# A change to a kernel

A Trainium2 kernel in Tile for eight cores. Each change is traced through the code before it is run; then its result is given, and at the end why.

## The inputs

From the reference program:

~~~python
kernel_name = 'mk_macaron_d1_jaxref_r4_fe6fb5'
~~~

The reference program's inputs, by name, type and shape, before any split over the cores:

~~~text
L0_attn_u: bfloat16 [2, 1024, 512]
L0_attn_W_in: bfloat16 [2320, 512]
L0_attn_conv_w: bfloat16 [1280, 1, 4]
L0_attn_conv_b: bfloat16 [1280]
L0_attn_dt_bias: bfloat16 [16]
L0_attn_A_log: bfloat16 [16]
L0_attn_D: bfloat16 [16]
L0_attn_norm_w: bfloat16 [1024]
L0_attn_W_out: bfloat16 [512, 1024]
L0_ffn_W_router: bfloat16 [512, 8]
L0_ffn_We_gate: bfloat16 [8, 512, 352]
L0_ffn_We_up: bfloat16 [8, 512, 352]
L0_ffn_We_down: bfloat16 [8, 352, 512]
L0_ffn_Ws_gate: bfloat16 [512, 704]
L0_ffn_Ws_up: bfloat16 [512, 704]
L0_ffn_Ws_down: bfloat16 [704, 512]
~~~

## The kernel

This version passes the check below. Parts that the changes do not touch are left out, as marked.

~~~python
import contextlib
import numpy as np
import ml_dtypes
import concourse.bass as bass
import concourse.tile as tile
from concourse import mybir
from concourse.replica_groups import get_cc_xor_peer_info
F32 = mybir.dt.float32
BF = mybir.dt.bfloat16
I32 = mybir.dt.int32
AF = mybir.ActivationFunctionType
OP = mybir.AluOpType
AX = mybir.AxisListType
NE, DE, DS, D = 8, 352, 704, 512
HALO = 4
CAP = 96
EC = 3
T1 = 256 + HALO
GROUPS = [list(range(8))]
def input_shard_spec():
    return {}
def kernel(tc, ins, outs):
    nc = tc.nc
    out = outs[0]
    u = ins["L0_attn_u"][:, :, :].rearrange("b s d -> (b s) d")
    W_in, W_out = ins["L0_attn_W_in"], ins["L0_attn_W_out"]
    P = 128
    i = np.arange(P)
    eye_d = nc.inline_tensor(np.eye(P).astype(ml_dtypes.bfloat16), name="eye")
    NH = NE * HALO
    cst = np.zeros((P, NH + 3 * P), np.float32)
    cst[CAP:CAP + HALO, 0:NH] = np.tile(np.eye(HALO), (1, NE))
    cst[:, NH:NH + CAP] = i[None, :CAP] + 1.0
    cst[:, NH + CAP:NH + 128] = 1000.0
    cst[:, NH + 128:NH + 256] = (i[:, None] > i[None, :])
    cst[:, NH + 256:NH + 384] = (i[:, None] <= i[None, :])
    cst_d = nc.inline_tensor(cst.astype(ml_dtypes.bfloat16), name="cst")
    msk = np.zeros((8 * P, 6), np.float32)
    for r in range(8):
        q = r % 4
        msk[r * P:(r + 1) * P, 0] = 0.0 if q == 0 else 1.0
        for k in range(3):
            msk[r * P:(r + 1) * P, 1 + k] = 1.0 if k < q else 0.0
        msk[r * P:(r + 1) * P, 4] = i < 64
        msk[r * P:(r + 1) * P, 5] = i >= 64
    msk_d = nc.inline_tensor(msk, name="msk")
    pid = nc.partition_id()
    with tc.sbuf_pool(name="w", bufs=1) as W, \
            tc.sbuf_pool(name="a", bufs=1) as A, \
            tc.psum_pool(name="ps", bufs=4) as PS:
        def wk(shape, dt=F32):
            return PS.tile(shape, dt, tag="wk", name="wk")
        def acc(shape, dt=F32):
            return PS.tile(shape, dt, tag="acc", name="acc")
        def warm(n):
            pw_ = wk([P, P])
            for _ in range(n):
                tc.keep_in_program_order(nc.tensor.matmul(pw_[:], lhsT=ident, rhs=ident, start=True, stop=True))
        stage = contextlib.ExitStack()
        L2 = stage.enter_context(tc.sbuf_pool(name="l2", bufs=1))
        f1s = contextlib.ExitStack()
        F1 = f1s.enter_context(tc.sbuf_pool(name="f1", bufs=1))
        H1 = f1s.enter_context(tc.sbuf_pool(name="h1", bufs=3))
        wr = W.tile([P, 4, NE], BF, name="wr")
        x_h = F1.tile([P, D], BF, name="x_h")
        nc.vector.memset(x_h[:], 0.0)
        x_m = F1.tile([P, 2, D], BF, name="x_m")
        id_t = W.tile([P, 3 * P], BF, name="id_t")
        cb_t = W.tile([P, NH + 5 * P], BF, name="cb_t")
        nc.scalar.dma_start(out=id_t[:, 0:P], in_=eye_d[:, :])
        nc.scalar.dma_start(out=cb_t[:, 0:NH + 3 * P], in_=cst_d[:, :])
        for c in range(2):
            nc.sync.dma_start(out=x_m[:, c, :], in_=u[bass.ds(pid * 256 + c * P, P), :])
        nc.sync.dma_start(out=x_h[0:HALO, :], in_=u[bass.ds((pid * 256 + 2048 - HALO) % 2048, HALO), :])
        nc.sync.dma_start(out=wr[:], in_=ins["L0_ffn_W_router"][:, :].rearrange("(k p) e -> p k e", p=P))
        ident, ident0, ident2 = id_t[:, 0:P], id_t[:, 0:2 * P], id_t[:, 2 * P:]
        hslot, slots = cb_t[0:CAP + HALO, 0:NH], cb_t[:, NH:NH + CAP + HALO]
        sgt, tri, trio = (cb_t[:, NH + a0 * P:NH + a1 * P] for a0, a1 in ((1, 2), (2, 3), (2, 4)))
        ones, onesd = cb_t[:, NH + 3 * P:NH + 4 * P], cb_t[:, NH + 4 * P:]
        nc.gpsimd.memset(ones, 1.0)
        nc.gpsimd.memset(onesd, 1.0 / D)
        nc.gpsimd.memset(id_t[:, P:2 * P], 0.0)
        nc.gpsimd.tensor_scalar_mul(ident2, ident, 2.0)
        sg = W.tile([P, 4, 6 * P], BF, name="sg")
        su = W.tile([P, 4, 6 * P], BF, name="su")
        sd = W.tile([P, 6, D], BF, name="sd")
        eg = W.tile([P, 4, NE * DE + 32], BF, name="eg")
        eu = W.tile([P, 4, NE * DE + 32], BF, name="eu")
        ed = W.tile([P, NE * EC, D], BF, name="ed")
        nc.vector.memset(eg[:, :, NE * DE:], 0.0)
        nc.gpsimd.memset(sg[:, :, DS:], 0.0)
        nc.gpsimd.memset(su[:, :, DS:], 0.0)
        nc.gpsimd.memset(sd[64:, 5, :], 0.0)
        nc.vector.memset(eu[:, :, NE * DE:], 0.0)
        wsg = ins["L0_ffn_Ws_gate"][:, :].rearrange("(k p) h -> p k h", p=P)
        wsu = ins["L0_ffn_Ws_up"][:, :].rearrange("(k p) h -> p k h", p=P)
        for a0, a1 in ((0, 256), (256, DS)):
            nc.sync.dma_start(out=sg[:, :, a0:a1], in_=wsg[:, :, a0:a1])
            nc.sync.dma_start(out=su[:, :, a0:a1], in_=wsu[:, :, a0:a1])
        wsd = ins["L0_ffn_Ws_down"]
        nc.sync.dma_start(out=sd[:, 0:5, :], in_=wsd[0:640, :].rearrange("(m p) d -> p m d", p=P))
        nc.sync.dma_start(out=sd[0:64, 5, :], in_=wsd[640:704, :])
        weg, weu = ins["L0_ffn_We_gate"], ins["L0_ffn_We_up"]
        wed = ins["L0_ffn_We_down"]
        winT = W.tile([P, 4, 2320], BF, name="winT")
        woT = W.tile([P, 8, D], BF, name="woT")
        mk = W.tile([P, 6], F32, name="mk")
        cw = W.tile([P, 10, 4], BF, name="cw")
        cbias = W.tile([P, 10], BF, name="cbias")
        nw = W.tile([P, 8], BF, name="nw")
        hp = W.tile([1, 48], BF, name="hp")
        for e in range(NE):
            nc.sync.dma_start(out=eg[:, :, e * DE:(e + 1) * DE], in_=weg[e].rearrange("(k p) h -> p k h", p=P))
            nc.sync.dma_start(out=eu[:, :, e * DE:(e + 1) * DE], in_=weu[e].rearrange("(k p) h -> p k h", p=P))
            nc.sync.dma_start(out=ed[:, e * EC:e * EC + 2, :], in_=wed[e, 0:256, :].rearrange("(m p) d -> p m d", p=P))
            nc.sync.dma_start(out=ed[0:96, e * EC + 2, :], in_=wed[e, 256:352, :])
            if e == 1:
                nc.sync.dma_start(out=mk[:], in_=msk_d[bass.ds(pid * P, P), :])
                nc.sync.dma_start(out=cw[:], in_=ins["L0_attn_conv_w"][:, :, :].rearrange("(k p) o t -> p k (o t)", p=P))
                nc.sync.dma_start(out=cbias[:], in_=ins["L0_attn_conv_b"][:].rearrange("(k p) -> p k", p=P))
                nc.sync.dma_start(out=nw[:], in_=ins["L0_attn_norm_w"][:].rearrange("(k p) -> p k", p=P))
                for j, nm in enumerate(("L0_attn_dt_bias", "L0_attn_A_log", "L0_attn_D")):
                    nc.sync.dma_start(out=hp[:, j * 16:(j + 1) * 16], in_=ins[nm][:].rearrange("(o k) -> o k", o=1))
        for r0, r1 in ((1024, 2320), (0, 1024)):
            nc.sync.dma_start_transpose(out=winT[:, :, r0:r1], in_=W_in[r0:r1, :])
        nc.sync.dma_start_transpose(out=woT[:], in_=W_out[:, :])
        cs = W.tile([P, NE], F32, name="cs")
        nhalf = W.tile([P, 4], F32, name="nhalf")
        nc.vector.memset(nhalf[:], -0.5)
        phase = {"load": None, "acts": []}
        def nosync(later, earlier):
            tc.add_manual_dep(later.ins, earlier.ins.name,
                              mybir.DependencyInfo(mybir.DependencyClass.NoSync, mybir.DependencyReason.DATA), reason="table set")
        def tset(name):
            ld = nc.scalar.preload_act_table_set(name)
            for a_ in phase["acts"]:
                nosync(ld, a_)
            phase["load"], phase["acts"] = ld, []
        def act(*args, **kw):
            a_ = nc.scalar.activation(*args, **kw)
            nosync(a_, phase["load"])
            phase["acts"].append(a_)
            return a_
        SILU, EXPS = "silu_and_others", "natural_log_exp_and_others"
        tset(SILU)
        def rsqrt_pow(dst, src, n):
            return nc.gpsimd.tensor_tensor(dst, src, nhalf[:src.shape[0], :n], OP.pow)
        def route(F, lg, n, tag, cmb, mask=None, half=None):
            top = F.tile([P, n, 8], F32, name="top_" + tag)
            sel = F.tile([P, n, NE], F32, name="sel_" + tag)
            two = F.tile([P, n, 8], F32, name="two_" + tag)
            nc.vector.memset(two[:], -3.0e38)
            for j in range(n):
                nc.vector.max(top[:, j, :], lg[:, j, :])
            ex = F.tile([P, n, NE], F32, name="ex_" + tag)
            nc.vector.tensor_tensor(ex[:], lg[:], top[:, :, 0:1].to_broadcast([P, n, NE]), OP.subtract)
            th = F.tile([P, n, NE], F32, name="th_" + tag)
            if half is None:
                act(th[:], ex[:], AF.Tanh, scale=0.5)
            for j in range(0 if half is None else n):
                act(th[:, j, :], ex[:, j, :], AF.Tanh, scale=half[:, j:j + 1])
            yield
            nc.vector.tensor_copy(two[:, :, 0:2], top[:, :, 0:2])
            for j in range(n):
                nc.vector.match_replace(sel[:, j, :], two[:, j, :], lg[:, j, :], -3.0e38)
            nc.vector.tensor_tensor(sel[:], sel[:], lg[:], OP.not_equal)
            if mask is not None:
                nc.vector.tensor_copy(mask[:], sel[:, 0:2, :])
            yield
            nc.vector.tensor_scalar(ex[:], th[:], -1.0, 1.0, OP.mult, OP.add)
            nc.vector.reciprocal(ex[:], ex[:])
            nc.vector.scalar_tensor_tensor(ex[:], th[:], 1.0, ex[:], OP.add, OP.mult)
            sm = F.tile([P, n], F32, name="sm_" + tag)
            nc.vector.tensor_reduce(sm[:], ex[:], AX.X, OP.add)
            yield
            nc.vector.reciprocal(sm[:], sm[:])
            nc.vector.tensor_tensor(sel[:], sel[:], ex[:], OP.mult)
            nl = cmb.shape[3]
            wb = sm[:, :].unsqueeze(2).to_broadcast([P, n, NE])
            if nl == 1:
                nc.vector.tensor_tensor(cmb[:, :, :, 0], sel[:], wb, OP.mult)
            else:
                nc.vector.tensor_tensor(sel[:], sel[:], wb, OP.mult)
                nc.vector.tensor_copy(cmb[:, :, :, 0], sel[:])
                nc.vector.tensor_tensor(cmb[:, :, :, 1], sel[:], cmb[:, :, :, 0], OP.subtract)
            yield
        hselw = W.tile([HALO, CAP + HALO], BF, name="hselw")
        nc.vector.memset(hselw[:], 0.0)
        nc.vector.tensor_copy(hselw[:, CAP:], ident[:HALO, :HALO])
        hsel = hselw[:]
        class Moe:
            def __init__(self, F, H, halo, xn, xT, cmb, sdt, tag, nb=3):
                self.nb = nb
                self.F, self.H, self.halo, self.xn, self.xT, self.cmb, self.sdt = F, H, halo, xn, xT, cmb, sdt
                self.w = w = CAP + halo
                self.msk = F.tile([P, 2, NE], BF, name="msk" + tag)
                self.q = F.tile([P, 2, NE], BF, name="q" + tag)
                self.G = [F.tile([P, NE, w], BF, name=f"G{c}" + tag) for c in range(2)]
                self.S = F.tile([w, NE, halo + 256], BF, name="S" + tag)
                self.gate = F.tile([w, NE], F32, name="gate" + tag)
                self.xg = F.tile([P, 4, NE, w], BF, name="xg" + tag)
                self.m1 = F.tile([1, 1], F32, name="m1" + tag)
                self.flag = F.tile([1, 1], I32, name="flag" + tag)
                if halo:
                    for k in range(4):
                        nc.vector.tensor_copy(self.xg[:, k, :, CAP:], xT[:, k, 0:halo].unsqueeze(1).to_broadcast([P, NE, halo]))
                    nc.vector.tensor_copy(self.S[:, :, 0:halo], hslot.rearrange("p (e t) -> p e t", e=NE))
            def place(self):
                msk, w = self.msk, self.w
                pq = wk([P, 3, NE])
                nc.tensor.matmul(pq[:, 0, :], lhsT=tri, rhs=msk[:, 0, :], start=True, stop=True)
                nc.tensor.matmul(pq[:, 1, :], lhsT=ones, rhs=msk[:, 0, :], start=True, stop=False)
                nc.tensor.matmul(pq[:, 1, :], lhsT=tri, rhs=msk[:, 1, :], start=False, stop=True)
                for c in range(2):
                    nc.tensor.matmul(pq[:, 2, :], lhsT=ones, rhs=msk[:, c, :], start=c == 0, stop=c == 1)
                nc.vector.tensor_tensor(self.q[:], pq[:, 0:2, :], msk[:], OP.mult)
                self.hot(0)
                nc.vector.tensor_reduce(self.m1[:], pq[0:1, 2, :], AX.X, OP.max)
                nc.vector.tensor_scalar(self.flag[:], self.m1[:], float(CAP), None, OP.is_gt)
            def hot(self, hf):
                es, w = slice(4 * hf, 4 * hf + 4), self.w
                for c in range(2):
                    nc.vector.tensor_tensor(self.G[c][:, es], slots[:, :w].unsqueeze(1).to_broadcast([P, 4, w]),
                                            self.q[:, c, es].unsqueeze(2).to_broadcast([P, 4, w]), OP.is_equal)
            def gather(self, hf):
                es = slice(4 * hf, 4 * hf + 4)
                for k in range(4):
                    px_ = wk([P, 4, self.w])
                    for c in range(2):
                        nc.tensor.matmul(px_[:].rearrange("p e s -> p (e s)"), lhsT=self.xn[c][:, k * P:(k + 1) * P],
                                         rhs=self.G[c][:, es, :].rearrange("p e s -> p (e s)"), start=c == 0, stop=c == 1)
                    if k % 2:
                        nc.vector.tensor_copy(self.xg[:, k, es, 0:CAP], px_[:, :, 0:CAP])
                    else:
                        nc.scalar.copy(self.xg[:, k, es, 0:CAP], px_[:, :, 0:CAP])
                if hf == 0 and self.halo:
                    self.hot(1)
            def gates(self):
                nl = self.cmb.shape[3]
                pg_ = wk([self.w, NE, nl])
                if self.halo:
                    nc.tensor.matmul(pg_[:].rearrange("p e l -> p (e l)"), lhsT=hsel, rhs=self.cmb[:HALO, 2].rearrange("p e l -> p (e l)"),
                                     start=True, stop=False)
                for e in range(NE):
                    for c in range(2):
                        nc.tensor.matmul(pg_[:, e, :], lhsT=self.G[c][:, e, :], rhs=self.cmb[:, c, e, :],
                                         start=c == 0 and not self.halo, stop=c == 1 and (not self.halo or e == NE - 1))
                if nl == 1:
                    nc.vector.tensor_copy(self.gate[:], pg_[:, :, 0])
                else:
                    nc.vector.tensor_reduce(self.gate[:], pg_[:], AX.X, OP.add)
            def sT(self, hf):
                pt = wk([self.w, 4, 2, P], BF)
                for e in range(4):
                    for c in range(2):
                        nc.tensor.transpose(pt[:, e, c, :], self.G[c][:, 4 * hf + e, :], ident)
                nc.scalar.copy(self.S[:, 4 * hf:4 * hf + 4, self.halo:], pt[:].rearrange("p e c t -> p e (c t)"))
            def ups(self, e, exact):
# ... lines 259 to 264 left out
                s_ = self.H.tile([P, EC, self.w], self.sdt, tag="es", name="es")
                h_ = self.H.tile([P, EC, self.w], BF, tag="eh", name="eh")
# ... lines 267 to 270 left out
            def downs(self, e, h_):
                py = wk([self.w, D])
                for j in range(EC):
                    w_ = min(P, DE - j * P)
                    self.pin = nc.tensor.matmul(py[:], lhsT=h_[:w_, j, :], rhs=ed[:w_, e * EC + j, :], start=j == 0, stop=j == EC - 1)
                y_ = self.H.tile([self.w, D], BF, tag="ey", bufs=self.nb, name="ey")
                nc.scalar.mul(y_[:], py[:], self.gate[:, e:e + 1])
                return y_
            def overflow(self, add):
                F, H = self.F, self.H
                rv = nc.values_load(self.flag[:], min_val=0, max_val=1)
                with tc.If(rv != 0):
                    go = F.tile([P, 2, NE], F32, name="go")
                    gs = F.tile([P, 2, NE], F32, name="gs")
# ... lines 285 to 287 left out
                    with tc.For_i(0, NE, 1) as e:
                        ho = []
                        for j in range(EC):
# ... lines 291 to 296 left out
                            s_ = H.tile([P, 256], self.sdt, tag="os", bufs=1, name="os")
                            h_ = H.tile([P, 256], BF, tag=f"oh{j}", bufs=1, name="oh")
# ... lines 299 to 325 left out
                def prev():
                    ys[e] = self.downs(e, hs.pop(e))
                    scat(e - 2, ys.pop(e - 2))
                    scat(e - 1, ys.pop(e - 1))
                return prev, lambda: scat(e, ys.pop(e))
        chunks = []
        for m in range(6):
            w_ = P
            chunks.append((sg, su, m * P, w_, sd[:w_, m, :], []))
        for m in range(NE * EC):
            e, j = divmod(m, EC)
            w_ = min(P, DE - j * P)
            chunks.append((eg, eu, e * DE + j * P, w_, ed[:w_, m, :], [(0, w_, e)]))
        NCH = len(chunks)
        def ffn(H, xT, T, cbr, seq, down, hdt, late_ok=False, keep=False, depth=1):
            pend = []
            for item in seq:
                if callable(item):
                    item()
                    continue
                ci, (a0, a1) = item
                g_, u_, c0, w_, dw, segs = chunks[ci]
                n = a1 - a0
                pg, pu = wk([P, n]), wk([P, n])
                for k in range(4):
                    nc.tensor.matmul(pg[:w_, :], lhsT=g_[:, k, c0:c0 + w_], rhs=xT[:, k, a0:a1], start=k == 0, stop=k == 3)
                for k in range(4):
                    nc.tensor.matmul(pu[:w_, :], lhsT=u_[:, k, c0:c0 + w_], rhs=xT[:, k, a0:a1], start=k == 0, stop=k == 3)
                if late_ok and a0 == P:
                    h_ = H.tile([P, P], BF, tag=f"hl{ci}", bufs=1, name="s_")
                else:
                    h_ = H.tile([P, T], hdt if segs else BF, tag="s" if segs else "h2", name="s_")
                act(h_[:w_, :n], pg[:w_, :], AF.Silu)
                nc.vector.tensor_tensor(h_[:w_, :n], h_[:w_, :n], pu[:w_, :], OP.mult)
                if segs:
                    h2 = H.tile([P, T], BF, tag="h2", name="h2")
                    for p0, p1, e in reversed(segs):
                        nc.vector.tensor_tensor(h2[0:p1, :n], h_[0:p1, :n], cbr[0:p1, e, a0:a1], OP.mult)
                    h_ = h2
                pend.append((ci, h_, w_, dw, a0, a1))
                if len(pend) > depth:
                    down(*pend.pop(0))
            if keep:
                return lambda pin: [down(*p_, pin=pin) for p_ in pend]
            while pend:
                down(*pend.pop(0))
        t1 = [(HALO, P), (HALO + P, P), (0, HALO)]
        rows1 = [(x_m[:, 0, :], P), (x_m[:, 1, :], P), (x_h[:], P)]
        mv = F1.tile([P, 3, 2], F32, name="mv")
        rs = F1.tile([P, 3], F32, name="rs")
        xns = [F1.tile([P, D], BF, name=f"xn{j}") for j in range(3)]
        for js in ((0, 1), (2,)):
            for j in js:
                st = F1.tile([P, 6], F32, name=f"st{j}")
                b_ = nc.vector.bn_stats(st[:], rows1[j][0])
                if j == 2:
                    nosync(b_, rsA)
                nc.vector.bn_aggr(mv[:, j, :], st[:])
            sl = slice(js[0], js[-1] + 1)
            rsA = nc.vector.tensor_scalar_add(rs[:, sl], mv[:, sl, 1], 1e-5)
            rsqrt_pow(rs[:, sl], rs[:, sl], len(js))
            for j in js:
                nc.vector.tensor_scalar(xns[j][:], rows1[j][0], mv[:, j, 0:1], rs[:, j:j + 1], OP.subtract, OP.mult)
        xrT = F1.tile([P, 4, T1], BF, name="xrT")
        xT = F1.tile([P, 4, T1], BF, name="xT")
        def tp(dst, rows, tiles, T, eng):
            for hf in range(2):
                pt = wk([P, 2, T], BF)
                for kk in range(2):
                    k = hf * 2 + kk
                    for ap, (c0, n) in zip(rows, tiles):
                        nc.tensor.transpose(pt[:, kk, c0:c0 + n], ap[:, k * P:(k + 1) * P], ident[:, :n])
                if eng[hf] == "v":
                    nc.vector.tensor_copy(dst[:, 2 * hf:2 * hf + 2, :], pt[:])
                else:
                    nc.scalar.copy(dst[:, 2 * hf:2 * hf + 2, :], pt[:])
        nA = HALO + P
        poA = [acc([P, 2, nA]) for _ in range(2)]
        poB = acc([P, 4, P])
        zrow = F1.tile([1, 512], BF, name="zrow")
        nc.vector.memset(zrow[:], 0.0)
        for p_ in (poA[0][:], poA[1][:], poB[:]):
            n_ = p_.shape[1] * p_.shape[2]
            nc.tensor.matmul(p_.rearrange("p a b -> p (a b)"), lhsT=ones[0:1, :], rhs=zrow[:, :n_], start=True, stop=False)
        tp(xrT, [ap for ap, _ in rows1], t1, T1, "aa")
        warm(15)
        tp(xT, xns, t1, T1, "va")
        warm(6)
        pl = wk([P, 4, NE])
        for j, (c0, r) in enumerate(t1):
            for k in range(4):
                nc.tensor.matmul(pl[:r, j, :], lhsT=xrT[:, k, c0:c0 + r], rhs=wr[:, k, :], start=k == 0, stop=k == 3)
        for k in range(4):
            nc.tensor.matmul(pl[:, 3, :], lhsT=ones, rhs=wr[:, k, :], start=k == 0, stop=k == 3)
        cmb1 = F1.tile([P, 3, NE, 2], BF, name="cmb1")
        moe1 = Moe(F1, H1, HALO, xns, xT, cmb1, F32, "1", NE)
        def router1():
            lg = F1.tile([P, 3, NE], F32, name="lg1")
            nc.vector.memset(lg[:], 0.0)
            nc.vector.tensor_copy(cs[:], pl[:, 3, :])
            nm = F1.tile([P, 3], F32, name="nm")
            nc.vector.tensor_scalar_mul(nm[:], mv[:, :, 0], -1.0)
            for j, (c0, r) in enumerate(t1):
                nc.vector.scalar_tensor_tensor(lg[:r, j, :], cs[:r], nm[:r, j:j + 1], pl[:r, j, :], OP.mult, OP.add)
            yield
            nc.vector.tensor_tensor(lg[:], lg[:], rs[:, :].unsqueeze(2).to_broadcast([P, 3, NE]), OP.mult)
            rt = route(F1, lg, 3, "1", cmb1, moe1.msk)
            next(rt)
            yield
            next(rt)
            moe1.place()
            yield
            for _ in rt:
                pass
            yield
            moe1.gather(0)
            yield
        hpb = W.tile([P, 48], F32, name="hpb")
        Dcol = W.tile([P, 1, 8], F32, name="Dcol")
        cwf = W.tile([P, 10, 4], F32, name="cwf")
        cbf = W.tile([P, 10], F32, name="cbf")
        nwf = W.tile([P, 8], F32, name="nwf")
        identf = W.tile([P, P], F32, name="identf")
        nc.gpsimd.tensor_copy(identf[:], ident)
        dg = W.tile([P, 10, 4, P], BF, name="dg")
        dD = W.tile([P, 8, P], BF, name="dD")
        def to_cols(dst, src):
            v = src.rearrange("p k (j two) -> p k j two", two=2)
            nc.vector.tensor_scalar_mul(dst, v[:, :, :, 0], mk[:, 4:5])
            return nc.vector.scalar_tensor_tensor(dst, v[:, :, :, 1], mk[:, 5:6], dst, OP.mult, OP.add)
        def setup():
            php = wk([P, 48])
            nc.tensor.matmul(php[:], lhsT=ones[0:1, :], rhs=hp[:], start=True, stop=True)
            nc.vector.tensor_copy(hpb[:], php[:])
            to_cols(Dcol[:], hpb[:, 32:48].unsqueeze(1))
            nc.gpsimd.tensor_copy(cwf[:], cw[:])
            nc.gpsimd.tensor_copy(cbf[:], cbias[:])
            nc.gpsimd.tensor_copy(nwf[:], nw[:])
            for k in (8, 0, 1, 2, 3, 4, 5, 6, 7, 9):
                for t in range(4):
                    nc.gpsimd.tensor_scalar_mul(dg[:, k, t, :], ident, cwf[:, k, t:t + 1])
        nm3 = A.tile([P, 2], F32, name="nm3")
        st3 = A.tile([P, 2, 6], F32, name="st3")
        mv3 = A.tile([P, 2, 2], F32, name="mv3")
        rs3 = A.tile([P, 2], F32, name="rs3")
        scB, dnB = {}, {}
        laterB = []
        def down1(ci, h_, w_, dw, a0, a1, pin=None):
            for k in range(4):
                lw_ = dw[:, k * P:(k + 1) * P]
                if a0 == 0:
                    m_ = nc.tensor.matmul(poA[k // 2][:, k % 2, :], lhsT=lw_, rhs=h_[:w_, 0:nA], start=False, stop=False)
                    if pin is not None:
                        nosync(m_, pin)
                if a1 == T1:
                    m_ = nc.tensor.matmul(poB[:, k, :], lhsT=lw_, rhs=h_[:w_, nA - a0:T1 - a0], start=False, stop=ci == 5 and k == 3)
                    if ci == 5 and k == 3:
                        nosync(m_, scB[0])
                        nosync(m_, dnB[0])
                    dnB[0] = m_
                if ci == 0:
                    kx = slice(k * P, (k + 1) * P)
                    nc.tensor.matmul(poA[k // 2][:, k % 2, HALO:], lhsT=x_m[:, 0, kx], rhs=ident2, start=False, stop=False)
                    nc.tensor.matmul(poA[k // 2][:, k % 2, 0:HALO], lhsT=x_h[:, kx], rhs=ident2[:, :HALO], start=False, stop=False)
                    nc.tensor.matmul(poB[:, k, :], lhsT=x_m[:, 1, kx], rhs=ident2, start=False, stop=False)
        r1 = router1()
        def step(g):
            return lambda: next(g, None)
        def scat1(e, y_):
            for k in range(4):
                m_ = nc.tensor.matmul(poA[k // 2][:, k % 2, :], lhsT=y_[:, k * P:(k + 1) * P], rhs=moe1.S[:, e, 0:nA], start=False,
                                      stop=e == NE - 1 and k % 2 == 1)
                if k == 0:
                    nosync(m_, moe1.pin)
            laterB.append((e, y_))
        def scat1_b(n):
            for _ in range(n):
                e, y_ = laterB.pop(0)
                for k in range(4):
                    scB[0] = nc.tensor.matmul(poB[:, k, :], lhsT=y_[:, k * P:(k + 1) * P], rhs=moe1.S[:, e, nA:T1], start=False, stop=False)
        def over1(c, py, go):
            yo = H1.tile([P, D], F32, tag="yo", bufs=1, name="yo")
            nc.vector.tensor_scalar_mul(yo[:], py[:], go)
            for k in range(4):
                dst = poA[k // 2][:, k % 2, HALO:] if c == 0 else poB[:, k, :]
                nc.tensor.matmul(dst, lhsT=yo[:, k * P:(k + 1) * P], rhs=identf[:], start=False, stop=False)
        x1HL = L2.tile([P, 2, 4, T1], BF, name="x1HL", tag="x1HL")
        xcs = L2.tile([P, 2, 4, T1], BF, name="xcs", tag="xcs")
        xn2T = L2.tile([P, 4, T1], BF, name="xn2T", tag="xn2T")
        x1T, x1lo = x1HL[:, 0], x1HL[:, 1]
        def ln2_part(b):
            c0, n = (0, nA) if b == 0 else (nA, P)
            src = [poA[0][:], poA[1][:]] if b == 0 else [poB[:, 0:2, :], poB[:, 2:4, :]]
            cl = slice(c0, c0 + n)
            if b == 0:
                nc.vector.tensor_scalar_mul(x1T[:, 0:2, cl], src[0], 0.5)
                nc.scalar.mul(x1T[:, 2:4, cl], src[1], 0.5)
            else:
                nc.scalar.mul(x1T[:, :, cl], poB[:], 0.5)
            pm = wk([P, n])
            for k in range(4):
                nc.tensor.matmul(pm[:], lhsT=onesd, rhs=x1T[:, k, cl], start=k == 0, stop=k == 3)
            yield
            for hf in range(2):
                ks = slice(2 * hf, 2 * hf + 2)
                nc.vector.tensor_tensor(xcs[:, 0, ks, cl], x1T[:, ks, cl], pm[:].unsqueeze(1).to_broadcast([P, 2, n]), OP.subtract)
                nc.scalar.square(xcs[:, 1, ks, cl], xcs[:, 0, ks, cl])
            yield
            pv = wk([P, 2])
            grp = [(0, HALO + b * P, P)] + ([(1, 0, HALO)] if b == 0 else [])
            for j, t0, r in grp:
                for k in range(4):
                    nc.tensor.matmul(pv[:r, j:j + 1], lhsT=xcs[:, 1, k, t0:t0 + r], rhs=onesd[:, 0:1], start=k == 0, stop=k == 3)
            rv = L2.tile([P, 2], F32, name=f"rv{b}")
            if b == 0:
                nc.vector.memset(rv[:], 1.0)
            for j, t0, r in grp:
                nc.vector.tensor_scalar_add(rv[:r, j:j + 1], pv[:r, j:j + 1], 1e-5)
            ng = len(grp)
            pw = rsqrt_pow(rv[:, :ng], rv[:, :ng], ng)
            if b == 0:
                nc.vector.tensor_scalar_mul(rv[:, 1:2], rv[:, 1:2], mk[:, 0:1])
            yield
            pr = wk([P, n])
            for j, t0, r in grp:
                nc.tensor.matmul(pr[:, t0 - c0:t0 - c0 + r], lhsT=rv[:r, j:j + 1].to_broadcast([r, P]), rhs=identf[:r, :r],
                                 start=True, stop=True)
            xo = nc.vector.tensor_tensor(xn2T[:, :, cl], xcs[:, 0, :, cl], pr[:].unsqueeze(1).to_broadcast([P, 4, n]), OP.mult)
            yield pw, xo
            for hf in range(2):
                ks = slice(2 * hf, 2 * hf + 2)
                s_ = src[hf][:, :, HALO:] if b == 0 else src[hf]
                m_ = slice(HALO + b * P, HALO + (b + 1) * P)
                nc.vector.scalar_tensor_tensor(x1lo[:, ks, m_], s_, 0.5, x1T[:, ks, m_], OP.mult, OP.subtract)
        LATE1 = 3
        seq1 = []
        for ci in range(6):
            seq1 += [(ci, (0, T1 if ci < LATE1 else nA)), step(r1)]
        gA, gB = ln2_part(0), ln2_part(1)
        first1 = ffn(H1, xT, T1, None, seq1, down1, F32, keep=True, depth=2)
        for _ in r1:
            pass
        moe1.overflow(over1)
        prev, last1 = moe1.run(scat1, True, first1, setup)
        tail = [(ci, (nA, T1)) for ci in range(LATE1, 6)]
        ffn(H1, xT, T1, None, [prev, tail[0], last1, step(gA), lambda: scat1_b(3), tail[1], step(gA), lambda: scat1_b(3), step(gA),
                             lambda: scat1_b(2), tail[2], step(gA)], down1, F32)
        f1s.close()
        mbs = contextlib.ExitStack()
        MB = mbs.enter_context(tc.sbuf_pool(name="mb", bufs=1, reuse_waits="tile"))
        tset(EXPS)
        Aneg = MB.tile([P, 16], F32, name="Aneg")
        act(Aneg[:], hpb[:, 16:32], AF.Exp)
        dts = MB.tile([P, 2, 16], F32, name="dts")
        a_bf = MB.tile([P, 2, 16], BF, name="a_bf")
        al = [MB.tile([P, 16, P], BF, name=f"al{c}", tag=f"al{c}") for c in range(2)]
        def dt_part(c):
            pdt = wk([P, 16])
            for k in range(4):
                nc.tensor.matmul(pdt[:], lhsT=xn2T[:, k, HALO + c * P:HALO + (c + 1) * P], rhs=winT[:, k, 2304:2320],
                                 start=k == 0, stop=k == 3)
            dtr = MB.tile([P, 16], F32, name=f"dtr{c}")
            d_ = nc.vector.tensor_tensor(dtr[:], pdt[:], hpb[:, 0:16], OP.add)
            ab = MB.tile([P, 16], F32, name=f"ab{c}")
            nc.scalar.activation(ab[:], dtr[:], AF.Abs)
            act(ab[:], ab[:], AF.Exp, scale=-1.0)
            act(ab[:], ab[:], AF.Ln, bias=1.0)
            nc.vector.scalar_tensor_tensor(dts[:, c, :], dtr[:], 0.0, ab[:], OP.max, OP.add)
            nc.vector.scalar_tensor_tensor(a_bf[:, c, :], dts[:, c, :], -1.0, Aneg[:], OP.mult, OP.mult)
            return d_
        def al_part(c):
            for hs, eng in ((slice(0, 8), nc.gpsimd), (slice(8, 16), nc.gpsimd if c else nc.vector)):
                o_ = eng.tensor_tensor(al[c][:, hs], sgt.unsqueeze(1).to_broadcast([P, 8, P]),
                                  a_bf[:, c, hs].unsqueeze(2).to_broadcast([P, 8, P]), OP.mult)
                if c == 0:
                    nosync(o_, dtr1 if hs.start else powB)
                if hs.start == 0:
                    p_ = o_
            return p_
        xbc = MB.tile([P, 10, T1], BF, name="xbc", tag="xbc")
# ... lines 606 to 619 left out
        L = MB.tile([P, 2, 16, P], BF, name="L")
        ET = [MB.tile([P, 8, P], BF, name=f"ET{c}") for c in range(2)]
        def decay_l(c, q):
            pL = wk([P, 4, P])
            for hh in range(4):
                nc.tensor.matmul(pL[:, hh, :], lhsT=al[c][:, q * 4 + hh, :], rhs=tri, start=True, stop=True)
            act(L[:, c, q * 4:(q + 1) * 4, :], pL[:], AF.Exp)
        def decay_e(c, g):
            pE = wk([P, 4, P])
            for h in range(8 * g, 8 * g + 8):
                nc.tensor.matmul(pE[64 * (h % 2):64 * (h % 2) + 64, (h // 2) % 4, :], lhsT=a_bf[:, c, h:h + 1].to_broadcast([P, 64]),
                                 rhs=tri, start=True, stop=True)
            act(ET[c][:, 4 * g:4 * g + 4, :], pE[:], AF.Exp)
        def decay(c):
            for q in range(4):
                decay_l(c, q)
            for g in range(2):
                decay_e(c, g)
# ... lines 638 to 657 left out
        every = [MB.tile([P, 8, 4, P], BF, name=f"every{g}") for g in range(2)]
        evt = MB.tile([P, 8, 16], F32, name="evt")
        pay = [MB.tile([P, 4, P], BF, name=f"pay{g}") for g in range(2)]
# ... lines 661 to 664 left out
        tot = MB.tile([P, 16], F32, name="tot")
        tc_ = nc.vector.tensor_copy(tot[:], psm[:, 4, :])
        al1_ = al_part(1)
        for j in range(8):
            nosync(nc.gpsimd.tensor_scalar_mul(dD[:, j, :], ident, Dcol[:, 0, j:j + 1]), al1_)
        ces = contextlib.ExitStack()
        cc = ces.enter_context(tc.collective(replica_groups=GROUPS, shared_outs=[every[0][:], every[1][:], evt[:]], sems=3))
        for sig in cc.barrier_signals:
            tc.add_manual_dep(sig, al0_.ins.name,
                              mybir.DependencyInfo(mybir.DependencyClass.NoSync, mybir.DependencyReason.DATA), reason="queue")
        inc0 = cc.remote_dma_broadcast_einops(evt[:], tot[:], remote_sem=cc.sems[0], repeat="R p f -> S p R f")
        wt = MB.tile([P, 4, 16], F32, name="wt")
        act(wt[:], psm[:, 0:4, :], AF.Exp)
        nc.vector.tensor_tensor(wt[:, 0:2, :], wt[:, 0:2, :], dts[:], OP.mult)
        dec0 = MB.tile([P, 1, 8], F32, name="dec0")
        for _ in range(2):
            next(iB)
        with tc.issue_after(tc_.ins):
            for k in range(8):
                nc.vector.tensor_scalar_mul(woT[:, k, :], woT[:, k, :], nwf[:, k:k + 1])
        with tc.issue_after(xnB.ins):
            next(gA, None)
            next(gB, None)
        OFF = HALO - 3
        xsT = MB.tile([P, 8, 256], BF, name="xsT", tag="xsT")
        BT = MB.tile([P, 256], BF, name="BT")
        CT = MB.tile([P, 256], BF, name="CT")
        Bt = MB.tile([P, 2, P], BF, name="Bt")
        Xd = MB.tile([P, 2, 1024], BF, name="Xd", tag="Xd")
        XS = MB.tile([P, 2, 1024], BF, name="XS", tag="XS")
        X0 = MB.tile([P, 1024], BF, name="X0", tag="X0")
        def bc16(ap):
            return ap.unsqueeze(2).to_broadcast([P, 16, 64])
        def hv(ap):
            return ap.rearrange("p (h q) -> p h q", h=16)
        tset(SILU)
        def conv(k, dst):
            pb = wk([P, 256])
            for t in range(4):
                nc.tensor.matmul(pb[:], lhsT=dg[:, k, t, :], rhs=xbc[:, k, OFF + t:OFF + t + 256], start=t == 0, stop=t == 3)
            act(dst, pb[:], AF.Silu, bias=cbf[:, k:k + 1])
        conv(8, BT[:])
        to_cols(dec0[:], wt[:, 3:4, :])
        def h8(ap):
            return ap.rearrange("p (h q) -> p h q", h=8)
        def b8(ap, g):
            return ap[:, 8 * g:8 * g + 8].unsqueeze(2).to_broadcast([P, 8, 64])
        incs, pxt = [], []
        def bt_rows():
            pt = wk([P, 2, P], BF)
            for c in range(2):
                nc.tensor.transpose(pt[:, c, :], BT[:, c * P:(c + 1) * P], ident)
            nc.vector.tensor_copy(Bt[:], pt[:])
        def state(g):
            pS = wk([P, 4, P])
            for jj in range(4):
                j = g * 4 + jj
                for c in range(2):
                    nc.tensor.matmul(pS[:, jj, :], lhsT=XS[:, c, j * P:(j + 1) * P], rhs=Bt[:, c, :], start=c == 0, stop=c == 1)
            nc.scalar.copy(pay[g][:], pS[:])
            incs.append(cc.remote_dma_broadcast_einops(every[g][:].rearrange("p r j n -> p r (j n)"),
                                                       pay[g][:].rearrange("p j n -> p (j n)"),
                                                       remote_sem=cc.sems[1 + g], repeat="R p f -> S p R f"))
        for g in range(2):
# ... lines 729 to 735 left out
            for c in range(2):
                for jj in range(4):
                    nc.tensor.transpose(pt[:, c, jj, :], xsT[:, 4 * g + jj, c * P:(c + 1) * P], ident)
            for c in range(2):
                xs_ = nc.vector.tensor_tensor(h8(XS[:, c, gs]), h8(pt[:, c].rearrange("p j q -> p (j q)")), b8(wt[:, c], g), OP.mult)
                if g:
                    nosync(xs_, lw_)
            if g == 0:
                cc.wait_inc(cc.sems[0], inc0, acquire=[evt[:]])
                base = pid // 4 * 4
                tl = MB.tile([P, 2, 16], F32, name="tl")
                nc.vector.tensor_copy(tl[:], evt[:, bass.ds(base + 1, 2), :])
                lws = MB.tile([P, 3, 16], F32, name="lws")
# ... lines 749 to 751 left out
                ws = MB.tile([P, 3, 16], F32, name="ws")
# ... lines 753 to 757 left out
                wcol = MB.tile([P, 3, 8], F32, name="wcol")
# ... lines 759 to 763 left out
        def xd(c):
            for g in range(2):
                gs = slice(512 * g, 512 * (g + 1))
                xd_ = nc.vector.tensor_tensor(h8(Xd[:, c, gs]), h8(pxt[g][:, c].rearrange("p j q -> p (j q)")), b8(dts[:, c], g), OP.mult)
                nosync(xd_, xs_)
        def mm_(c):
            for q in range(2):
                qs = slice(q * 8, (q + 1) * 8)
                nc.vector.tensor_tensor(L[:, c, qs, :], L[:, c, qs, :], G[:, c, :].unsqueeze(1).to_broadcast([P, 8, P]), OP.mult)
# ... lines 773 to 775 left out
        xd(0)
        X0_ = nc.gpsimd.tensor_tensor(hv(X0[:]), hv(Xd[:, 0, :]), bc16(wt[:, 2, :]), OP.mult)
        dg01 = MB.tile([P, 8, 2, P], BF, name="dg01", tag="al0")
        dg2 = MB.tile([P, 8, 1, P], BF, name="dg2")
        dgs = [dg01[:, :, 0], dg01[:, :, 1], dg2[:, :, 0]]
        for j in range(8):
            for k in range(3):
                if k == 2:
                    d_ = nc.gpsimd.tensor_scalar_mul(dgs[k][:, j, :], ident, wcol[:, k, j:j + 1])
                    if j >= 3:
                        nosync(d_, X0_)
                elif k == 1 and j % 2:
                    nc.scalar.mul(dgs[k][:, j, :], ident, wcol[:, k, j:j + 1])
                else:
                    nc.vector.tensor_scalar_mul(dgs[k][:, j, :], ident, wcol[:, k, j:j + 1])
        G = MB.tile([P, 2, P], BF, name="G")
        pG = wk([P, 2, P])
# ... lines 793 to 797 left out
        zsT = L2.tile([P, 8, 256], BF, name="zsT", tag="x1z")
# ... lines 799 to 806 left out
        S0 = MB.tile([P, 1024], BF, name="S0", tag="S0")
# ... lines 808 to 815 left out
        ydT = MB.tile([P, 2, 8, P], BF, name="ydT", tag="XS")
        EzT = ET
        def ydiag(c):
            cs_ = slice(c * P, (c + 1) * P)
            for g in range(2):
# ... lines 821 to 823 left out
                for jj in range(4):
# ... lines 825 to 830 left out
                    if c == 1:
                        f_ = nc.tensor.matmul(py[:, jj, :], lhsT=ident, rhs=yo[:, j, :], start=False, stop=False)
                    ms.append(f_)
                for jj in range(4):
# ... lines 835 to 842 left out
        def ez(c, eng=nc.vector):
            eng.tensor_tensor(EzT[c][:], ET[c][:], zsT[:, :, c * P:(c + 1) * P], OP.mult)
        x1 = L2.tile([P, 2, D], F32, name="x1", tag="xcs")
        def x1_rows(c):
            pt = wk([P, 4, P])
            for k in range(4):
                for hl in range(2):
                    nc.tensor.matmul(pt[:, k, :], lhsT=x1HL[:, hl, k, HALO + c * P:HALO + (c + 1) * P], rhs=ident,
                                     start=hl == 0, stop=hl == 1)
            x_ = nc.scalar.copy(x1[:, c, :], pt[:].rearrange("p k d -> p (k d)"))
            nosync(x_, sq_[c])
        ydiag(0)
        ez(0, nc.gpsimd)
        yo = MB.tile([P, 8, P], BF, name="yo", tag="X0")
        for g in range(2):
# ... lines 858 to 860 left out
            nc.vector.tensor_tensor(yo[:, 4 * g:4 * g + 4, :], pyo[:], ET[1][:, 4 * g:4 * g + 4, :], OP.mult)
        nc.gpsimd.tensor_tensor(ET[1][:], ET[1][:], dec0[:, 0, :].unsqueeze(2).to_broadcast([P, 8, P]), OP.mult)
        ez(1, nc.gpsimd)
        Sin = MB.tile([P, 1024], BF, name="Sin", tag="S0")
        for g in range(2):
# ... lines 866 to 872 left out
        rr = MB.tile([P, 2], F32, name="rr")
        sq_ = {}
        def mix(c):
            cs_ = slice(c * P, (c + 1) * P)
            yq = MB.tile([P, 2, 8, P], BF, name=f"yq{c}", tag="xbc" if c == 0 else "Xd")
# ... lines 878 to 887 left out
        def proj(c, yq):
            px = acc([P, 512])
            pss = wk([P, 1])
            for k in range(8):
                nc.tensor.matmul(px[:], lhsT=yq[:, 0, k, :], rhs=woT[:, k, :], start=k == 0, stop=k == 7)
                if k == 5:
                    for j in range(8):
                        nc.tensor.matmul(pss[:], lhsT=yq[:, 1, j, :], rhs=ones[:, 0:1], start=j == 0, stop=j == 7)
            r_ = nc.vector.tensor_scalar(rr[:, c:c + 1], pss[:], 1.0 / 1024, 1e-5, OP.mult, OP.add)
            rsqrt_pow(rr[:, c:c + 1], rr[:, c:c + 1], 1)
            return r_, nc.vector.scalar_tensor_tensor(x2[:, c, :], px[:], rr[:, c:c + 1], x1[:, c, :], OP.mult, OP.add)
        def ln3_a(c):
            nc.vector.bn_stats(st3[:, c, :], x2[:, c, :])
            nc.vector.bn_aggr(mv3[:, c, :], st3[:, c, :])
            b_ = nc.vector.tensor_scalar_add(rs3[:, c:c + 1], mv3[:, c, 1:2], 1e-5)
            rsqrt_pow(rs3[:, c:c + 1], rs3[:, c:c + 1], 1)
            return b_
# ... lines 905 to 908 left out
        x2 = L2.tile([P, 2, D], F32, name="x2", tag="x1z")
        proj(0, yq0)
        x1_rows(1)
        x3 = L2.tile([P, 2, 1024], BF, name="x3", tag="x1HL")
        xT3 = x3[:, 0].rearrange("p (k t) -> p k t", k=4)
        xn3 = [x3[:, 1, c * D:(c + 1) * D] for c in range(2)]
        x2hl = [L2.tile([P, 2, D], BF, name="x2hl0", tag="xn2T")]
        def norm3(c):
            return nc.vector.tensor_scalar(xn3[c], x2[:, c, :], mv3[:, c, 0:1], rs3[:, c:c + 1], OP.subtract, OP.mult)
        lo_ = {}
        def hilo(c, b_):
            nc.scalar.copy(x2hl[c][:, 0, :], x2[:, c, :])
            nosync(nc.vector.tensor_scalar_mul(nm3[:, c:c + 1], mv3[:, c, 0:1], -1.0), b_)
            lo_[c] = nc.vector.tensor_tensor(x2hl[c][:, 1, :], x2[:, c, :], x2hl[c][:, 0, :], OP.subtract)
            nosync(lo_[c], b_)
# ... lines 924 to 934 left out
        xr3 = F2.tile([P, 2, 2, 4, P], BF, name="xr3")
        x2hl.append(F2.tile([P, 2, D], BF, name="x2hl1"))
        rsh = F2.tile([P, 2], F32, name="rsh")
        lg2 = F2.tile([P, 2, NE], F32, name="lg2")
        def raw(c):
            for hl in range(2):
                pt = wk([P, 4, P], BF)
                for k in range(4):
                    nc.tensor.transpose(pt[:, k, :], x2hl[c][:, hl, k * P:(k + 1) * P], ident)
                (nc.vector.tensor_copy if hl else nc.scalar.copy)(xr3[:, c, hl], pt[:])
        def logits(c):
            pl = wk([P, NE])
            for hl in range(2):
                for k in range(4):
                    nc.tensor.matmul(pl[:], lhsT=xr3[:, c, hl, k, :], rhs=wr[:, k, :], start=hl == 0 and k == 0, stop=hl == 1 and k == 3)
            nc.vector.scalar_tensor_tensor(lg2[:, c, :], cs[:], nm3[:, c:c + 1], pl[:], OP.mult, OP.add)
        def t3(dst, row, c, eng):
            pt = wk([P, 4, P], BF)
            for k in range(4):
                nc.tensor.transpose(pt[:, k, :], row[:, k * P:(k + 1) * P], ident)
            if eng == "v":
                nc.vector.tensor_copy(dst[:, :, c * P:(c + 1) * P], pt[:])
            else:
                nc.scalar.copy(dst[:, :, c * P:(c + 1) * P], pt[:])
        def ln3_b(c):
            if c:
                nosync(norm3(c), lo_[c])
            t3(xT3, xn3[c], c, "a")
            nc.vector.tensor_scalar_mul(rsh[:, c:c + 1], rs3[:, c:c + 1], 0.5)
        cmb2 = F2.tile([P, 2, NE, 1], BF, name="cmb2")
# ... lines 965 to 984 left out
        def scat2(e, y_):
            nosync(nc.tensor.matmul(pf0[:], lhsT=moe2.S[:, e, 0:P], rhs=y_[:], start=False, stop=e == NE - 1), moe2.pin)
            later.append((e, y_))
        def scat2_b():
            for e, y_ in later:
                for v in range(2):
                    sc_last[v] = nc.tensor.matmul(pf1[v][:], lhsT=moe2.S[:, e, P:256], rhs=y_[:, v * 256:(v + 1) * 256], start=False, stop=False)
            later.clear()
        goh = F2.tile([P, 1], F32, name="goh")
        def over2(c, py, go):
            nc.vector.tensor_scalar_mul(goh[:], go, 0.5)
            nc.vector.scalar_tensor_tensor(x2[:, c, :], py[:], goh[:], x2[:, c, :], OP.mult, OP.add)
# ... lines 997 to 1000 left out
        def down_half(v, ci, hc, w_, dw):
            m_ = nc.tensor.matmul(pf1[v][:], lhsT=hc, rhs=dw[:, v * 256:(v + 1) * 256], start=ci == 0, stop=ci == 5)
            if v in dn_last:
                nosync(m_, dn_last[v])
            dn_last[v] = m_
            if ci == 5:
                nosync(m_, sc_last[v])
        def down2(ci, h_, w_, dw, a0, a1, pin=None):
            if a0 == 0:
                m_ = nc.tensor.matmul(pf0[:], lhsT=h_[:w_, 0:P], rhs=dw, start=ci == 0, stop=False)
                if pin is not None:
                    nosync(m_, pin)
            if a1 == 256:
                args = (ci, h_[:w_, P - a0:256 - a0], w_, dw)
                down_half(0, *args)
                if ci >= LATE:
                    late.append(args)
                else:
                    down_half(1, *args)
# ... lines 1020 to 1024 left out
        fin0 = F2.tile([P, D], BF, name="fin0")
        fin1 = [F2.tile([P, 256], BF, name=f"fin1{v}") for v in range(2)]
        all0 = F2.tile([P, 8, D], BF, name="all0")
        all1 = [F2.tile([P, 8, 256], BF, name=f"all1{v}") for v in range(2)]
        ov = out[:, :, :].rearrange("b s d -> (b s) d").rearrange("(r c p) d -> c p r d", c=2, p=P)
        LATE = 1
        c0_, c1_ = (0, P), (P, 256)
        seq2 = [(0, c0_), (1, c0_), step(r2), step(r2), (2, c0_), (3, c0_), step(r2), (4, c0_), (0, c1_), step(r2), (5, c0_), step(r2)]
        with tc.collective(replica_groups=GROUPS, shared_outs=[all0[:], all1[0][:], all1[1][:]], sems=3) as cc:
# ... lines 1034 to 1039 left out
            def last():
                last2()
                nc.vector.scalar_tensor_tensor(fin0[:], pf0[:], 0.5, x2[:, 0, :], OP.mult, OP.add)
# ... lines 1043 to 1048 left out
            for arm in tc.SwitchCoreId([mybir.EngineType.Pool, mybir.EngineType.SP], n=256):
                rank = arm.logical % 8
                if rank == 0:
                    cc.wait_entry_barrier(synchronizes=[all0[:]])
                    for n_, (fin, al_, o_) in enumerate(parts):
                        nc.sync.dma_start(out=o_[:, 0, :], in_=fin[:])
                        cc.wait_inc(cc.sems[n_], 4 * 8 + 3 * 16, acquire=[al_[:]])
                        nc.sync.dma_start(out=o_[:, 1:8, :], in_=al_[:, 1:8, :])
                else:
                    peer = get_cc_xor_peer_info(arm.logical, rank, node_id_4=arm.node_id_4)
# ... lines 1059 to 1063 left out
~~~

## The check

Each version is built for the chip and then run in the instruction-level simulator with its race detector on. The run must end, and the outputs must be finite and agree with the reference within bounds. A version can fail by a data race, a semaphore race, a deadlock, NaN or inf, wrong values, a read of memory that it has not written, or a refusal by the build. The simulator fills memory that was never written with NaN and refuses most reads of bytes that still belong to an earlier tile. Tile gives a tile its slot at its first write; tiles of one tag take their slots in the order in which the code first writes them, while other ready work may be reordered; a deadlock over slots is found when the kernel is built.

## Change 1, to the kernel above

~~~diff
--- before.py
+++ after.py
@@ -105,9 +105,8 @@
         winT = W.tile([P, 4, 2320], BF, name="winT")
         woT = W.tile([P, 8, D], BF, name="woT")
         mk = W.tile([P, 6], F32, name="mk")
-        cw = W.tile([P, 10, 4], BF, name="cw")
-        cbias = W.tile([P, 10], BF, name="cbias")
-        nw = W.tile([P, 8], BF, name="nw")
+        cw = F1.tile([10, 4 * P], BF, name="cw")
+        cbn = F1.tile([18, P], BF, name="cbn")
         hp = W.tile([1, 48], BF, name="hp")
         for e in range(NE):
             nc.sync.dma_start(out=eg[:, :, e * DE:(e + 1) * DE], in_=weg[e].rearrange("(k p) h -> p k h", p=P))
@@ -116,9 +115,9 @@
             nc.sync.dma_start(out=ed[0:96, e * EC + 2, :], in_=wed[e, 256:352, :])
             if e == 1:
                 nc.sync.dma_start(out=mk[:], in_=msk_d[bass.ds(pid * P, P), :])
-                nc.sync.dma_start(out=cw[:], in_=ins["L0_attn_conv_w"][:, :, :].rearrange("(k p) o t -> p k (o t)", p=P))
-                nc.sync.dma_start(out=cbias[:], in_=ins["L0_attn_conv_b"][:].rearrange("(k p) -> p k", p=P))
-                nc.sync.dma_start(out=nw[:], in_=ins["L0_attn_norm_w"][:].rearrange("(k p) -> p k", p=P))
+                nc.sync.dma_start(out=cw[:], in_=ins["L0_attn_conv_w"][:, :, :].rearrange("(k p) o t -> k (p o t)", p=P))
+                nc.sync.dma_start(out=cbn[0:10, :], in_=ins["L0_attn_conv_b"][:].rearrange("(k p) -> k p", p=P))
+                nc.sync.dma_start(out=cbn[10:18, :], in_=ins["L0_attn_norm_w"][:].rearrange("(k p) -> k p", p=P))
                 for j, nm in enumerate(("L0_attn_dt_bias", "L0_attn_A_log", "L0_attn_D")):
                     nc.sync.dma_start(out=hp[:, j * 16:(j + 1) * 16], in_=ins[nm][:].rearrange("(o k) -> o k", o=1))
         for r0, r1 in ((1024, 2320), (0, 1024)):
@@ -458,9 +457,13 @@
             nc.tensor.matmul(php[:], lhsT=ones[0:1, :], rhs=hp[:], start=True, stop=True)
             nc.vector.tensor_copy(hpb[:], php[:])
             to_cols(Dcol[:], hpb[:, 32:48].unsqueeze(1))
-            nc.gpsimd.tensor_copy(cwf[:], cw[:])
-            nc.gpsimd.tensor_copy(cbf[:], cbias[:])
-            nc.gpsimd.tensor_copy(nwf[:], nw[:])
+            pc = wk([P, 58], BF)
+            nc.tensor.transpose(pc[:, 40:58], cbn[:], ident[0:18, 0:18])
+            for t in range(4):
+                nc.tensor.transpose(pc[:, t * 10:(t + 1) * 10], cw[:].rearrange("k (p t) -> k t p", t=4)[:, t, :], ident[0:10, 0:10])
+            nc.vector.tensor_copy(cwf[:], pc[:, 0:40].rearrange("p (t k) -> p k t", t=4))
+            nc.vector.tensor_copy(cbf[:], pc[:, 40:50])
+            nc.vector.tensor_copy(nwf[:], pc[:, 50:58])
             for k in (8, 0, 1, 2, 3, 4, 5, 6, 7, 9):
                 for t in range(4):
                     nc.gpsimd.tensor_scalar_mul(dg[:, k, t, :], ident, cwf[:, k, t:t + 1])
~~~

### Trace

1. The hunks in order.
 - Hunk 1: `cw` goes from a W tile `[P, 10, 4]` to an F1 tile `[10, 4 * P]`. `cbias` and `nw` become one F1 tile, `cbn`, `[18, P]`.
 - Hunk 2: the three sync-queue loads now fill `cw[k, (p o t)]`, `cbn[0:10]` and `cbn[10:18]`.
 - Hunk 3: in `setup`, three GpSimd casts go. In their place come a PSUM tile `pc = wk([P, 58], BF)`, one 18-row transpose, four 10-row transposes, and three VectorE copies into `cwf`, `cbf` and `nwf`.
 - No collective semaphore or collective buffer is touched.

2. Do the loads have the right shapes? `cwf` is `[P, 10, 4]`, so the conv weight has 1280 rows of 4 taps. The pattern `"(k p) o t -> k (p o t)"` with p=128 has strides p=4, o=4 (count 1), t=1, which merge into one run of 512. That gives 10 rows of 512 against the tile's `[10, 512]`. The bias gives 10 rows of 128 and the norm weight 8 rows of 128. These fill partitions 0 to 9 and 10 to 17 of `cbn`, so all 18 rows are written. The SBUF side takes its partition from dim 0 and its last dim is contiguous, which is the form that the Trainium skill's DMA page asks for.

3. Does the index arithmetic land where the readers expect it?
 - `cw[k, 4p + t]` holds weight row 128k+p, tap t.
 - The view `"k (p t) -> k t p"` with t=4 makes p=128. Slice t is `[10, 128]` with a step of 4 elements.
 - Trip t=0 writes `pc[:, 0:10]`, t=1 writes `pc[:, 10:20]`, and t=3 writes `pc[:, 30:40]`.
 - Thus `pc[p, 10t + k]` is weight (128k+p, t). The copy through `"p (t k) -> p k t"` puts it in `cwf[p, k, t]`, the same value that the old load and cast gave.
 - Column 40+k is bias row k, read by `pc[:, 40:50]` into `cbf` `[P, 10]`. Column 50+k is norm row k, read by `pc[:, 50:58]` into `nwf` `[P, 8]`.
 - The old `"(k p) -> p k"` loads gave the same mapping, so the values agree.

4. Are the transposes legal, and do they damage one another? Output and input are both BF, and each identity is `ident[0:10, 0:10]` or `ident[0:18, 0:18]`, whose contraction size matches its 10 or 18 input rows. All operands start at partition 0. The Trainium skill's PSUM page says a 2-byte transpose writes pairs of slots as a 4-byte word, so odd counts or odd starts spill. Here the starts are bytes 0, 20, 40, 60 and 80, all multiples of 4, and the counts are 10 and 18, both even. No pair reaches into a neighbour's columns.

5. Five transposes share one bank, and each clears the bank's written-bits. Does that lose data? The clear affects bits and leaves data, and none of the five accumulates. All 58 columns are written before the copies read them. The open groups in `poA` and `poB` are `acc` tiles. Two live PSUM tiles do not share a bank, so their bits stay set.

6. Are the copies legal? GpSimd cannot read PSUM, and the diff uses `nc.vector.tensor_copy` for all three. Each has one PSUM input and an SBUF fp32 output. The bf16 reads start at bytes 0, 80 and 100, all on element boundaries. The strided read for `cwf` is an ordinary free-dim pattern. Legality is closed by the engine choice.

7. Which waits go with the removed casts? The GpSimd casts waited for the old loads, and the `dg` loop followed them on GpSimd. Now the transposes read `cw`, `cbn` and `ident`, the copies read `pc`, and `nc.gpsimd.tensor_scalar_mul(dg[:, k, t, :], ident, cwf[:, k, t:t + 1])` reads `cwf` across engines. All are tile accesses, so the dependency tracking generates the RAW waits, including one on each of the two `cbn` loads. The later readers `nwf[:, k:k + 1]` on VectorE and `cbf[:, k:k + 1]` on ScalarE get theirs in the same way.

8. Can the extra `wk` tile close a cycle over the four slots? `run` is left out, so the exact place where `setup` is called is not known. `php` is freed after `nc.vector.tensor_copy(hpb[:], php[:])`. `pc` needs only loads that sit before the `hp` loads on the sync queue, and `php` already waits for `hp`. Its readers write fresh W tiles and carry no manual edge, so they wait for no later `wk` tile. On the printed lines, `pl` is read by `router1`, which is drained by `for _ in r1` before `run`, and `gA` first steps in the tail sequence. `pc` therefore releases its slot without depending on any tile behind it. The hidden body of `run` leaves a small doubt.

9. Does F1 live long enough? `setup` is handed to `moe1.run`, whose body is left out, and the printed `prev` and `last1`, which the tail `ffn` calls, do not call it. `f1s.close()` stands after that `ffn`. The first reader of `hpb` after the close, `act(Aneg[:], hpb[:, 16:32], AF.Exp)`, already needs `setup` to have run. MB tiles that take over the bytes wait on the old accessors, now including the PE reads of `cw` and `cbn`.

10. Names and space. The printed code has no later use of the old `cbias`, `nw` or 3-D `cw`; everything downstream reads `cwf`, `cbf` and `nwf`. Neither `cw` nor `cbn` is rebound before `setup` runs. F1 grows by 1024 + 256 bytes per partition, while W shrinks by 160, each tile's bytes being padded to 32. W's printed tiles come to about 131 KB, L2 to about 15 KB, and the printed F1 and H1 tiles to about 50 KB. The usable limit is about 213 KB, so 1.2 KB fits unless the hidden `overflow` tiles are large.

11. Weighing. No step leaves a fault open. The riskiest new access is the packed bf16 transposes in one bank, closed by the even widths and 4-byte starts of `pc[:, t * 10:(t + 1) * 10]` and `pc[:, 40:58]`. Next is the extra `wk` slot at an unseen place in `run`, closed as far as printed by copies that depend on nothing later. The forecast is that the version should pass with unchanged values.

Verdict before the run: it passes the check (chance of passing: 88 in 100).

### Result

The version passed the check.

## Why change 1 passed

A near version was refused by the build:

~~~text
ValueError: Not enough space for pool "mb" with 65.0625 kb per partition, max_allocated=0 in MemoryType.SB. There was 64.09375 kb per partition left
Pool allocated at kernel.py:660
~~~

From that version to this one:

~~~diff
--- before.py
+++ after.py
@@ -106,6 +106,6 @@
         woT = W.tile([P, 8, D], BF, name="woT")
         mk = W.tile([P, 6], F32, name="mk")
-        cw = W.tile([10, 4 * P], BF, name="cw")
-        cbn = W.tile([18, P], BF, name="cbn")
+        cw = F1.tile([10, 4 * P], BF, name="cw")
+        cbn = F1.tile([18, P], BF, name="cbn")
         hp = W.tile([1, 48], BF, name="hp")
         for e in range(NE):
~~~

The deciding place is SBUF space when `mb` is allocated, after `f1s.close()`. The near version wrote `cw = W.tile([10, 4 * P], BF, name="cw")` and `cbn = W.tile([18, P], BF, name="cbn")`, in a pool that stays open to the end. Although they use only 10 and 18 partitions, the tiles take 1024 and 256 bytes on every partition.

Its message says `mb` needs 65.0625 kb and finds 64.09375 kb, 0.96875 kb (992 bytes) short. The two tiles, 1280 bytes or 1.25 kb, are more than that shortfall.

Here the lines are `F1.tile(...)`. `F1` is closed by `f1s.close()` before `MB = mbs.enter_context(...)`, so the 1280 bytes are free again. Counting from the message, that leaves about 65.34 kb, some 0.28 kb (288 bytes) more than `mb` needs; this margin is inferred, not printed. The 160 bytes of old tiles are gone from `W` in both versions, so they play no part in this difference.

The rule that decides is the message's: a pool must fit in the space left when it is allocated. The short life suffices because only `setup` reads `cw` and `cbn`; later code reads `cwf`, `cbf` and `nwf`.

The trace in hindsight. The forecast was right. Step 9 named the close that matters, "Does F1 live long enough?", and step 10 counted F1's growth of 1280 bytes and W's loss of 160. The sum in step 10 covers the phase with F1 and H1 open; the tighter allocation of `mb` was not summed there.

Step 8 is false in "`pc` needs only loads that sit before the `hp` loads on the sync queue": the transposes also read `ident`, loaded by `nc.scalar.dma_start(out=id_t[:, 0:P], in_=eye_d[:, :])`. The slot argument survives, since that load waits on no `wk` tile.

Steps 8 and 9 rested on the left-out body of `run`. The pass settles the doubts over the slot cycle and the hidden `overflow` tiles for the build and simulator; no chip run is shown.

To carry over. When a staging tile changes layout to few partitions and a long row, count its per-partition bytes in the pool that holds it, and check the space at each later pool allocation while that pool is still open, not just where the tile is used.
